# A change to a kernel

A Trainium2 kernel in raw Bass for eight cores. Each change is traced through the code before it is run; then its result is given, and at the end why.

## The inputs

From the reference program:

~~~python
kernel_name = 'mk_macaron_d1_jaxref_1024_383fa0'
~~~

The reference program's inputs, by name, type and shape, before any split over the cores:

~~~text
L0_attn_tokens: float32 [8, 2048, 1024]
L0_attn_Wq: float32 [1024, 1024]
L0_attn_bq: float32 [1024]
L0_attn_Wk: float32 [1024, 1024]
L0_attn_bk: float32 [1024]
L0_attn_Wv: float32 [1024, 1024]
L0_attn_bv: float32 [1024]
L0_attn_Wo: float32 [1024, 1024]
L0_attn_bo: float32 [1024]
L0_attn_dist_scale: float32 []
L0_attn_W1: float32 [1024, 4096]
L0_attn_b1: float32 [4096]
L0_attn_W2: float32 [4096, 1024]
L0_attn_b2: float32 [1024]
L0_attn_ln1_g: float32 [1024]
L0_attn_ln1_b: float32 [1024]
L0_attn_ln2_g: float32 [1024]
L0_attn_ln2_b: float32 [1024]
L0_ffn_Ws1: float32 [1024, 512]
L0_ffn_Ws2: float32 [512, 1024]
L0_ffn_W1: float32 [8, 1024, 512]
L0_ffn_W2: float32 [8, 512, 1024]
L0_ffn_Wr: float32 [1024, 8]
~~~

## The kernel

This version passes the check below. Parts that the changes do not touch are left out, as marked.

~~~python
import contextlib
import itertools
import numpy as np
import concourse.bass as bass
import concourse.mybir as mybir
from concourse.bass_utils import run_bass_kernel_spmd
F32 = mybir.dt.float32
BF16 = mybir.dt.bfloat16
I32 = mybir.dt.int32
AF = mybir.ActivationFunctionType
ALU = mybir.AluOpType
AX = mybir.AxisListType
T = 2048
D = 1024
NDC = 8
NE = 8
FE = 512
FF = 4096
NT = 16
WIDE = 3968
LN_EPS = 1e-5
VCOLS = 2048 + 15 * 1536
def vbase(uc):
    return 2048 + 1536 * (uc - 1) if uc else 0
def piece(w, r, c):
    return w[1024 * r:1024 * r + 1024, 512 * c:512 * c + 512].rearrange("(c p) f -> p c f", p=128)
def as8(a):
    return a.rearrange("p (c f) -> p c f", c=8)
class Seg:
    def __init__(self, tag):
        self.tag = tag
        self.steps = []
        self.ctr = {}
    def on(self, eng, fn, wait=(), inc=True):
        tok = None
        name = None
        if inc:
            name = self.tag + "_" + eng
            self.ctr[name] = self.ctr.get(name, 0) + 1
            tok = (name, self.ctr[name])
        self.steps.append((eng, fn, tuple(w for w in wait if w), (name, 1) if inc else None))
        return tok
    def dma(self, eng, sem, out, in_, wait=(), slow=False, transpose=False):
        name = self.tag + "_q" + sem
        prev = self.ctr.get(name, 0)
        self.ctr[name] = prev + 16
        w = [x for x in wait if x] + ([(name, prev)] if prev else [])
        if transpose:
            fn = lambda e: e.dma_start_transpose(out, in_)
        else:
            fn = lambda e: e.dma_start(out, in_, allow_slow_non_contiguous=slow)
        self.steps.append((eng, fn, tuple(w), (name, 16)))
        return (name, prev + 16)
    def all_tokens(self):
        return [(n, v) for n, v in self.ctr.items() if v > 0]
    def play(self, eng_name, eng, sems, seen):
        for (e, fn, waits, inc) in self.steps:
            if e != eng_name:
                continue
            for (s, v) in waits:
                if seen.get(s, 0) < v:
                    eng.wait_ge(sems[s], v)
                    seen[s] = v
            ins = fn(eng)
            if inc is not None:
                ins.then_inc(sems[inc[0]], inc[1])
class Kern:
    def __init__(self):
        self.nc = bass.Bass("TRN2", target_bir_lowering=False)
    def declare(self):
        nc = self.nc
        def din(name, shape, dtype=F32):
            return nc.dram_tensor(name, shape, dtype, kind="ExternalInput").ap()
        def dint(name, shape, dtype):
            return nc.dram_tensor(name, shape, dtype, kind="Internal").ap()
# ... lines 76 to 93 left out
        self.out_d = nc.dram_tensor("out", [T, D], F32, kind="ExternalOutput").ap()
# ... lines 95 to 103 left out
    def buffers(self, es):
        nc = self.nc
        sb = lambda name, shape, dtype: es.enter_context(nc.sbuf_tensor(name, shape, dtype))
# ... lines 107 to 127 left out
        self.PS = es.enter_context(nc.psum_tensor("PS", [128, 4096], F32))
# ... lines 129 to 156 left out
    def bank(self, i):
        return self.PS[:, 512 * i:512 * (i + 1)]
    def slot(self, k):
        return self.RG[:, 4096 * (k % 4):4096 * (k % 4 + 1)]
    def xnT1(self, dc, lo, n):
        return self.KT[:, T * dc + lo:T * dc + lo + n]
    def xnT2(self, dc, lo, n):
        c = 512 * dc + lo % 512
        return self.xnT2q(lo // 512)[:, c:c + n]
    def xnT2q(self, q):
        half = self.H1[:, :] if q < 2 else self.Y[:, :].bitcast(BF16)
        return half[:, 4096 * (q % 2):4096 * (q % 2) + 4096]
    def xnT2tile(self, i):
        return self.xnT2q(i // 4).rearrange("p (c t) -> p c t", c=8)[:, :, 128 * (i % 4):128 * (i % 4) + 128]
    def small(self):
        k = self.rk % 16
        self.rk += 1
        return [self.ring6[:, 6 * k + j:6 * k + j + 1] for j in range(6)]
    def small_mv(self):
        c = self.small()
        k = (self.rk - 1) % 16
        return c, self.ring6[:, 6 * k:6 * k + 2]
    def ln_stats(self, s, src, mv, wait):
        k = self.bk % 2
        self.bk += 1
        b = self.bns[k]
        s.on("vector", lambda e: e.bn_stats(b[:, 0:6], src[:, 0:512]), wait=list(wait) + [self.bns_done[k]])
        yield 0.69
        t = s.on("vector", lambda e: e.bn_stats(b[:, 6:12], src[:, 512:1024]))
        t = s.on("vector", lambda e: e.bn_aggr(mv, b[:, 0:12]), wait=[t])
        self.bns_done[k] = t
        self.t_stats = t
        yield 0.9
    def ln_rs(self, s, mv, rs, tmp, wait):
        t = s.on("scalar", lambda e: e.activation(tmp, mv[:, 1:2], AF.Ln, bias=LN_EPS, scale=1.0),
                 wait=list(wait) + [self.tok_consts])
        return s.on("scalar", lambda e: e.activation(rs, tmp, AF.Exp, bias=0.0, scale=-0.5), wait=[t])
    def ln_nm(self, s, mv, rs, nm, ng, t_rs):
        t = s.on("vector", lambda e: e.tensor_scalar_mul(ng, mv[:, 0:1], -1.0), wait=[self.t_stats])
        return s.on("scalar", lambda e: e.activation(nm, ng, AF.Identity, bias=0.0, scale=rs), wait=[t, t_rs])
    def mm(self, s, out, lhsT, rhs, first, last, wait=(), inc=False):
        return s.on("tensor", lambda e: e.matmul(out, lhsT, rhs, start=first, stop=last,
                                                 skip_group_check=True), wait=wait, inc=inc)
    def router(self, s, wait, k, mid=None):
# ... lines 201 to 205 left out
        def v(fn, w=()):
            last[0] = s.on("vector", fn, wait=[last[0]] + list(w))
            return last[0]
# ... lines 209 to 224 left out
        def table():
            v(lambda e: e.tensor_tensor(PR3, LT3, bc(self.v2), ALU.is_ge))
            v(lambda e: e.tensor_tensor(PR3, PR3, bc(self.rw), ALU.mult))
            v(lambda e: e.tensor_tensor(eq3, eq3, bc(self.rp1), ALU.mult))
            v(lambda e: e.tensor_add(self.PR, self.PR, self.eq1))
        return t, table
    def router_flag(self, s, t, bank_wait, k, ps):
        fm = self.fm[:, k:k + 1]
        tm = self.mm(s, ps[0:1, 0:1], fm, self.ones[:, 0:1], True, True,
                     wait=[t, self.tok_ones] + list(bank_wait), inc=True)
        return s.on("vector", lambda e: e.tensor_copy(self.flag[:, k:k + 1], ps[0:1, 0:1]), wait=[tm])
# ... lines 236 to 286 left out
        def tile_again(i, tmp, ta, st):
            mv = self.mv2[:, 2 * i:2 * i + 2]
            rs = self.rs2[:, i:i + 1]
            nm = self.nm2[:, i:i + 1]
            c = self.small()
            for _ in self.ln_stats(s, tmp, mv, [ta]):
                pass
            t = self.ln_rs(s, mv, rs, c[0], [self.t_stats])
            t = self.ln_nm(s, mv, rs, nm, c[1], t)
            sg = self.SG[:, 0:D]
            tx = s.on("scalar", lambda e: e.activation(sg, tmp, AF.Identity, bias=nm, scale=rs), wait=[t, st])
            return s.dma("sync", "tr", self.xnT2tile(i), sg, wait=[tx], transpose=True)
# ... lines 299 to 313 left out
        def load(lo, hi, eng="sync"):
            for i in range(lo, hi):
                x_tok.append(s.dma(eng, "x%d" % i, xs[i], self.x0_d[128 * i:128 * i + 128, :]))
# ... lines 317 to 354 left out
        def rows_stats(i, mv, c, wait):
            for _ in self.ln_stats(s, xs[i], mv, wait):
                pass
            return s.on("vector", lambda e: e.tensor_scalar_mul(c[1], mv[:, 0:1], -1.0), wait=[self.t_stats])
        def rows_out(i, mv, rs, nm, c, t):
            t = self.ln_rs(s, mv, rs, c[0], [t])
            t = s.on("scalar", lambda e: e.activation(nm, c[1], AF.Identity, bias=0.0, scale=rs), wait=[t])
            k = sk[0] % ns
            sk[0] += 1
            t = s.on("scalar", lambda e: e.activation(stag[k], xs[i], AF.Identity, bias=nm, scale=rs),
                     wait=[t, stag_free[k]])
            return k, t
        def stats1(i):
            c = self.small()
            half1[i] = c, rows_stats(i, self.mv1[:, 2 * i:2 * i + 2], c, [x_tok[i]])
        def apply1(i):
            c, t = half1[i]
            turned[i] = rows_out(i, self.mv1[:, 2 * i:2 * i + 2], c[2], c[3], c, t)
        def turn(i):
            k, t = turned[i]
            bk = 6 + i % 2
            ps = self.bank(bk).bitcast(BF16)
            for dc in range(NDC):
                tm = s.on("tensor", lambda e, dc=dc: e.transpose(
                    ps[:, 128 * dc:128 * dc + 128], stag[k][:, 128 * dc:128 * dc + 128], self.id[:, :]),
                    wait=[t, tid, bank_free[bk]] if dc == 0 else (), inc=dc == 7)
            stag_free[k] = tm
            turned[i] = tm
        def out1(i):
            bk = 6 + i % 2
            dst = self.KT[:, :].rearrange("p (c t) -> p c t", c=8)[:, :, 128 * i:128 * i + 128]
            src = self.bank(bk).bitcast(BF16).rearrange("p (c t) -> p c t", c=8)
            tr1[i] = s.on("vector", lambda e: e.tensor_copy(dst, src), wait=[turned[i]])
            bank_free[bk] = tr1[i]
# ... lines 389 to 410 left out
        def relu(j):
            b, fc = j // 4, j % 4
            bk, tm = ups[j]
            hf = self.AT[:, 2048 * (b % 2) + 512 * fc:2048 * (b % 2) + 512 * fc + 512]
            tr = s.on("scalar", lambda e: e.activation(hf, self.bank(bk), AF.Relu), wait=[tm, hs_free[b % 2]])
            bank_free[bk] = tr
            ups[j] = tr
        def square(j):
            b, fc = j // 4, j % 4
            hf = self.AT[:, 2048 * (b % 2) + 512 * fc:2048 * (b % 2) + 512 * fc + 512]
            th[b] = s.on("vector", lambda e: e.tensor_mul(hf, hf, hf), wait=[ups[j]])
            if fc == 3:
                bank_free[2] = s.on("vector", lambda e: e.tensor_copy(
                    self.LT[:, 32 * b:32 * b + 32], self.bank(2)[:, 0:32]), wait=[logits[b]])
# ... lines 425 to 439 left out
        def stats2(i):
            for dh in range(2):
                bk, tm = downs[i][dh]
                xh = xs[i][:, 512 * dh:512 * dh + 512]
                t = s.on("vector", lambda e, xh=xh, ps=self.bank(bk): e.scalar_tensor_tensor(
                    xh, ps, 0.5, xh, ALU.mult, ALU.add), wait=[tm])
                bank_free[bk] = t
            c = self.small()
            half2[i] = c, rows_stats(i, self.mv2[:, 2 * i:2 * i + 2], c, [t])
            spill[i] = s.dma("sync", "sp%d" % (i % 8), self.x1_d[128 * i:128 * i + 128, :], xs[i], wait=[t])
        def apply2(i):
            c, t = half2[i]
            k, tn = rows_out(i, self.mv2[:, 2 * i:2 * i + 2], self.rs2[:, i:i + 1], self.nm2[:, i:i + 1], c, t)
            tr2[i] = stag_free[k] = s.dma("sync", "tr%d" % k, self.xnT2tile(i), stag[k],
                                          wait=[tn, tdp[0] if i >= 8 else None], transpose=True)
            x_left[i] = [tn, spill[i]]
        def value(j):
            free = []
            a, e = vbase(j), vbase(j) + (2048 if j == 0 else 1536)
            for k in range(8):
                if a < 2048 * k + 2048 and 2048 * k < e:
                    free += x_left[k]
            if e > 16896:
                free += [st["up"]]
            if e > 20992:
                free += [st["down"]]
            return self.v_tile(s, j, free, [self.tok_ring[0], self.tok_ring[1], tr2[j]], bank_free)
        def table():
            ta = s.on("vector", lambda e: e.tensor_scalar_mul(self.ac, self.ac, -0.125), wait=[tds])
            tb = s.on("vector", lambda e: e.tensor_scalar_mul(self.nmb, self.ac, 2047.0), wait=[ta])
            tb = s.on("vector", lambda e: e.tensor_scalar(self.nmb, self.nmb, 0.0, -1.0, ALU.max, ALU.mult), wait=[tb])
            self.tok_bq = s.on("vector", lambda e: e.tensor_scalar_mul(self.bqc, self.bqc, 0.125), wait=[tcol])
            self.tok_bq = s.on("vector", lambda e: e.tensor_copy(self.wr[:, 64:72], self.bvc), wait=[tcol])
            tdp[0] = s.on("scalar", lambda e: e.activation(self.DP[:, :], wide, AF.Exp, bias=self.nmb, scale=self.ac),
                          wait=[tb, ta] + twds)
            self.tok_dp = tdp[0]
            trw = s.on("vector", lambda e: e.tensor_add(self.XT[0:1, :], self.XT[0:1, :], self.GC[0:1, 0:D]),
                       wait=[tr1a, tr1b])
            self.tok_row3 = s.dma("sync", "rc", self.rowc_d, self.XT[0:1, :], wait=[trw])
            self.tok_gc = s.dma("sync", "gc", self.GC.rearrange("p (r d) -> p r d", r=2),
                                self.rows_d[4:6, :].unsqueeze(0).broadcast_to([128, 2, D]), wait=[trw])
        T1, UP, DOWN, ROW2, VAL = 2, 6, 11, 12, 17
        for k in range(16 + VAL):
            v = value(k - VAL) if 0 <= k - VAL else iter(())
            on = lambda lag: 0 <= k - lag < 16
            if on(T1):
                turn(k - T1)
            if on(UP + 1):
                relu(k - UP - 1)
            if on(ROW2):
                stats2(k - ROW2)
            if on(0):
                stats1(k)
            if on(UP + 1):
                square(k - UP - 1)
            if on(T1):
                out1(k - T1)
            if on(1):
                apply1(k - 1)
            if on(UP):
                up((k - UP) // 4, (k - UP) % 4)
            next(v, None)
            if on(ROW2 + 1):
                apply2(k - ROW2 - 1)
            if on(DOWN):
                down(k - DOWN)
            next(v, None)
            if k == 16:
                table()
            if k - ROW2 - 1 == 11:
                self.tok_ring[2] = s.dma("gpsimd", "r2", as8(self.slot(2)), piece(self.Wk_d, 0, 0),
                                         wait=x_left[8] + x_left[9])
            if k - ROW2 - 1 == 15:
                self.tok_ring[3] = s.dma("gpsimd", "r3", as8(self.slot(3)), piece(self.Wq_d, 0, 0),
                                         wait=x_left[10] + x_left[11] + [tr2[15]])
                self.tok_wk1 = s.dma("gpsimd", "wk1", as8(self.HT[:, :]), piece(self.Wk_d, 0, 1),
                                     wait=x_left[12] + x_left[13])
                tflag, table_pr = self.router(s, [bank_free[2]], 0)
                table_pr()
            if k - VAL == 14:
                self.tok_flag1 = bank_free[2] = self.router_flag(s, tflag, [bank_free[2]], 0, self.bank(2))
        self.tok_qz = s.on("gpsimd", lambda e: e.memset(self.QP[:, 0:2048], 0.0), wait=x_left[14] + x_left[15])
        self.tok_gb = s.dma("sync", "gb", self.GB, self.rowc_d.broadcast_to([128, D]),
                            wait=[self.tok_row3] + x_left[15])
        self.tr2 = tr2
        self.spill = spill
        self.stag_free = stag_free
        self.bank_free = bank_free
        self.tok_moe_pe = st["down"]
    def v_tile(self, s, j, free, ready, bank_free):
        lo, step = vbase(j), 256 if j == 0 else 192
        tile = self.VV[:, lo:lo + 8 * step].rearrange("p (q c) -> p q c", c=step)
        to = s.on("gpsimd", lambda e: e.memset(tile[:, :, 64:step - 64], 1.0), wait=free)
        for hh in range(2):
            bk = 6 + hh
            w = self.slot(hh).rearrange("p (c f) -> p c f", c=8)
            for dc in range(NDC):
                tm = self.mm(s, self.bank(bk), self.xnT2(dc, 128 * j, 128), w[:, dc, :], dc == 0, dc == 7,
                             wait=ready + [bank_free[bk]] if dc == 0 else (), inc=dc == 7)
            dst = self.VV[:, lo + 4 * step * hh:lo + 4 * step * hh + 4 * step].rearrange(
                "p (q r c) -> p q r c", q=4, c=64)[:, :, 0:step // 64:step // 64 - 1, :]
            src = self.bank(bk).rearrange("p (q r c) -> p q r c", q=4, r=2)
            t = s.on("scalar", lambda e, dst=dst, src=src: e.activation(dst, src, AF.Identity, bias=0.0, scale=1.0),
                     wait=[tm] + list(free))
            bank_free[bk] = t
            if hh == 0:
                yield
        self.tok_v_pe = tm
        if j == 0:
            for h in range(1, 16):
                o = 256 * (h // 2) + 128 * (h % 2)
                to = s.on("gpsimd", lambda e, h=h, o=o: e.memset(self.VV[0:h, o:o + 128], 0.0),
                          wait=[t, to] if h == 1 else ())
        self.tok_v = [t, to]
    def chunk_list(self):
        out = [("Wq1", None, None)]
        for tb in range(4):
            out += [(("wo", tb, 0), self.wcWo[0], "wo0"), (("wo", tb, 1), self.wcWo[1], "wo1")]
            out += [(("ga", tb), self.rows_d[0:2, :], "ga")]
            for fh in range(2):
                out += [(("w1", tb, fg), self.wcW1[fg], "w1%d" % fg) for fg in range(4 * fh, 4 * fh + 4)]
                out += [(("w2", tb, dh, fq), self.wcW2[dh, fq], "w2%d%d" % (dh, fq))
                        for dh in range(2) for fq in (2 * fh, 2 * fh + 1)]
            out += [(("s1", tb), self.wcS1, "s1"), (("s2", tb), self.wcS2, "s2")]
        return out
    def ring_load(self, s, freed_by):
        if self.ring_next >= len(self.chunks):
            return
        name, src, kind = self.chunks[self.ring_next]
        k = self.ring_next + 4
        self.ring_next += 1
        dst = self.slot(k)
        sem = "r%d" % (k % 4)
        if kind is None:
            tok = s.dma("gpsimd", "rq", as8(dst), piece(self.Wq_d, 0, 1), wait=[freed_by])
        elif kind == "ga":
            tok = s.dma("sync", sem, dst.bitcast(F32).rearrange("p (r d) -> p r d", r=2),
                        src.unsqueeze(0).broadcast_to([128, 2, D]), wait=[freed_by])
        else:
            tok = s.dma("sync", sem, dst, src, wait=[freed_by, self.tok_wc[kind]])
        self.piece[name] = (k, tok)
    def fill_bank(self):
        k = self.fk % len(self.fbanks)
        self.fk += 1
        return self.fbanks[k]
    def w_piece(self, which, p):
        if which == "k":
            src, tok = (self.slot(2), self.tok_ring[2]) if p < 4 else (self.HT[:, :], self.tok_wk1)
        else:
            src, tok = (self.slot(3), self.tok_ring[3]) if p < 4 else (self.slot(4), self.piece["Wq1"][1])
        c = 128 * (p % 4)
        return src.rearrange("p (c f) -> p c f", c=8)[:, :, c:c + 128], tok
    def proj(self, s, which, p, tq):
        w, tokw = self.w_piece(which, p)
        bk = self.fill_bank()
        ps = self.bank(bk)
        tm = None
        for dc in range(NDC):
            tm = self.mm(s, ps, w[:, dc, :], self.xnT2(dc, 512 * tq, 512), dc == 0, dc == 7,
                         wait=[tokw, self.bank_free[bk]] + self.tr2[4 * tq:4 * tq + 4] if dc == 0 else (),
                         inc=dc == 7)
            if dc < 7:
                yield 1
        if which == "k":
            t = s.on("scalar", lambda e: e.activation(
                self.KT[:, T * p + 512 * tq:T * p + 512 * tq + 512], ps, AF.Identity,
                bias=self.bkc[:, p:p + 1], scale=1.0), wait=[tm, self.tok_cols, self.tok_moe_pe])
            self.bank_free[bk] = t
            self.tok_k[p] = t
        elif tq == 0:
            for hh in range(2):
                lo = 64 * hh
                t = s.on("scalar", lambda e, lo=lo, hh=hh: e.activation(
                    self.q_of(p, hh)[lo:lo + 64, :], ps[lo:lo + 64, :], AF.Identity,
                    bias=self.bqc[lo:lo + 64, p:p + 1], scale=0.125),
                    wait=[tm, self.tok_bq, self.tok_qz, self.q_used.get(p - 2)])
            self.bank_free[bk] = t
            self.tok_q[(0, p)] = [t]
        else:
            k = self.qk % 4
            self.qk += 1
            st = self.SG[:, 512 * k:512 * k + 512]
            t = s.on("vector", lambda e: e.tensor_scalar(
                st, ps, 0.125, self.bqc[:, p:p + 1], ALU.mult, ALU.add), wait=[tm, self.tok_bq] + self.qst[k])
            self.bank_free[bk] = t
            self.qst[k] = [s.dma("sync", "qs%d" % k, self.q_d[tq, p], st, wait=[t])]
            self.tok_qd[(tq, p)] = self.qst[k][0]
        if which == "k" and tq == 3 and p == 3:
            self.ring_load(s, tm)
        if which == "q" and tq == 3 and p == 3:
            self.tok_wq0_last = tm
        if which == "q" and tq == 1 and p == 7:
            self.ring_load(s, tm)
        self.tok_xn2_last = tm
        yield 1
    def out_row(self, s):
        tl = s.dma("sync", "ra2", self.XT[0:1, :], self.rows_d[2:3, :], wait=[self.tok_row3])
        toks = []
        for dh in range(2):
            kk, tw = self.piece[("wo", 0, dh)]
            w = self.slot(kk).rearrange("p (c f) -> p c f", c=8)
            bk = self.fill_bank()
            ps = self.bank(bk)
            for p in range(8):
                tm = self.mm(s, ps[0:1, :], self.wr[:, 64 + p:65 + p], w[:, p, :], p == 0, p == 7,
                             wait=[tw, self.bank_free[bk], self.tok_bq] if p == 0 else (), inc=p == 7)
                if p < 7:
                    yield 1
            xh = self.XT[0:1, 512 * dh:512 * dh + 512]
            t = s.on("vector", lambda e, xh=xh, ps=ps: e.tensor_add(xh, ps[0:1, :], xh), wait=[tm, tl])
            self.bank_free[bk] = t
            toks.append(t)
            yield 1
        f = self.XT[0:1, :]
        hi = [self.XT[32 * j:32 * j + 1, 0:512].bitcast(BF16) for j in range(1, 4)]
        td = []
        for j in range(3):
            t = s.on("vector", lambda e, j=j: e.tensor_copy(hi[j], f), wait=toks)
            for dh in range(2):
                td.append(s.dma("sync", "bo%d" % dh, self.bo6[3 * dh + j:3 * dh + j + 1, :],
                                hi[j][:, 512 * dh:512 * dh + 512], wait=[t]))
            if j < 2:
                toks = [s.on("vector", lambda e, j=j: e.tensor_sub(f, f, hi[j]), wait=[t])]
        self.tok_bo6 = td[-2:]
        self.tok_xt_free = td[-2:]
        self.ring_load(s, self.tok_wq0_last)
    def proj_stream(self, s):
        for p in range(1, 8):
            for tq in range(4):
                yield from self.proj(s, "k", p, tq)
            yield from self.proj(s, "q", p, 0)
            if p < 7:
                for tq in range(1, 4):
                    yield from self.proj(s, "q", p - 1, tq)
        yield from self.out_row(s)
        for tq, p in ((2, 6), (3, 6), (2, 7), (3, 7)):
            yield from self.proj(s, "q", p, tq)
        self.put("proj_y", self.tok_xn2_last)
        for p in (6, 7):
            yield from self.proj(s, "q", p, 1)
        self.put("proj")
    def v_weights(self, uc, h):
        o = 256 * (h // 2) + 128 * (h % 2) if uc == 0 else vbase(uc) + 192 * (h // 2) + 64 * (h % 2)
        return self.VV[:, o:o + 128]
    def q_of(self, p, hh):
        return self.QP[:, 1024 * (p % 2) + 512 * hh:1024 * (p % 2) + 512 * hh + 512]
    def unit_scores(self, s, n):
        tb, p, uc = n // 128, (n // 16) % 8, n % 16
        sl = n % 2
        po = self.PS[:, 1024 * sl:1024 * sl + 1024]
        for hh in range(2):
            tm = self.mm(s, po[:, 512 * hh:512 * hh + 512], self.KT[:, T * p + 128 * uc:T * p + 128 * uc + 128],
                         self.q_of(p, hh), True, True,
                         wait=self.slot_free[sl] + [self.tok_k[p]] + self.tok_q[(tb, p)] if hh == 0 else (),
                         inc=hh == 1)
        k = n % 4
        eb = self.EB[:, 1024 * k:1024 * k + 1024]
        te = s.on("scalar", lambda e: e.activation(eb, po, AF.Exp, bias=-12.0, scale=1.0),
                  wait=[tm, self.e_free[k], self.tok_consts])
        self.slot_free[sl] = [te]
        off = 1920 + 512 * tb - 128 * uc
        dp = self.DP[:, off:off + 512].unsqueeze(1).broadcast_to([128, 2, 512])
        eb3 = eb.rearrange("p (h t) -> p h t", h=2)
        self.tok_p[k] = s.on("vector", lambda e: e.tensor_tensor(eb3, eb3, dp, ALU.mult), wait=[te, self.tok_dp])
        if uc < 15:
            return
        g = 8 * tb + p
        self.q_used[g] = tm
        if 8 <= g + 2 < 32:
            tb2, p2 = (g + 2) // 8, (g + 2) % 8
            toks = []
            for hh in range(2):
                lo = 64 * hh
                toks.append(s.dma("sync", "ql%d" % hh, self.q_of(p2, hh)[lo:lo + 64, :],
                                  self.q_d[tb2, p2, lo:lo + 64, :], wait=[tm, self.tok_qd[(tb2, p2)]]))
            self.tok_q[(tb2, p2)] = toks
    def unit_pv(self, s, n):
        tb, p, uc = n // 128, (n // 16) % 8, n % 16
        k = n % 4
        tm = None
        for hh in range(2):
            tm = self.mm(s, self.bank(4 + hh), self.v_weights(uc, 2 * p + hh),
                         self.EB[:, 1024 * k + 512 * hh:1024 * k + 512 * hh + 512], uc == 0, uc == 15,
                         wait=[self.tok_p[k]] + self.tok_v + ([self.bank_free[4], self.bank_free[5]] if uc == 0 else [])
                         if hh == 0 else (), inc=hh == 1)
        self.e_free[k] = tm
        if uc < 15:
            return
        a, b = self.bank(4), self.bank(5)
        RT = self.RT
        s.on("scalar", lambda e: e.activation(RT[0:64, :], a[64:128, :], AF.Ln, bias=1e-30, scale=1.0),
             wait=[tm, self.tok_rtfree])
        t = s.on("scalar", lambda e: e.activation(RT[64:128, :], b[0:64, :], AF.Ln, bias=1e-30, scale=1.0))
        t = s.on("scalar", lambda e: e.activation(RT[:, :], RT[:, :], AF.Exp, bias=0.0, scale=-1.0), wait=[t])
        for hh, ps in ((0, a), (1, b)):
            lo = 64 * hh
            tv = s.on("vector", lambda e, lo=lo, ps=ps: e.tensor_tensor(
                self.AT[lo:lo + 64, 512 * p:512 * p + 512], ps[lo:lo + 64, :], RT[lo:lo + 64, :], ALU.mult),
                wait=[t, self.tok_wo_last])
            self.bank_free[4 + hh] = tv
        self.tok_rtfree = tv
        if p == 7:
            self.put(("at", tb), tv)
    def put(self, key, tok=None):
        self.done[key] = (self.now, tok)
    def need(self, key, lag=0):
        while key not in self.done or self.now < self.done[key][0] + lag * self.lagging:
            yield 0
        return
    def tok(self, key):
        return self.done[key][1]
    def row_stage(self):
        k = self.stk % 2
        self.stk += 1
        return k, self.SG[:, D * k:D * k + D]
    def post_rows(self, s, b):
        if b == 0:
            yield from self.need("proj_y")
            self.y_free = [self.tok("proj_y")] * 4
        Y = [self.Y[:, D * k:D * k + D] for k in range(4)]
        HTt = self.HT[:, :].rearrange("p (c t) -> p c t", c=8)
        gb = self.GB
        for tt in range(4):
            i = 4 * b + tt
            if b:
                yield from self.need(("out", b - 1, tt))
            self.put(("x1", b, tt), s.dma("sync", "y%d" % tt, Y[tt], self.x1_d[128 * i:128 * i + 128, :],
                                          wait=[self.y_free[tt], self.spill[i]]))
        while ("ga", b) not in self.piece:
            yield 0
        ga = self.slot(self.piece[("ga", b)][0]).bitcast(F32)
        tga = self.piece[("ga", b)][1]
        if b == 0:
            yield from self.need("proj")
            self.ht_free = [self.tok_xn2_last]
            self.stag_free = [self.qst[0] + self.qst[1], self.qst[2] + self.qst[3]]
        rss = [None] * 4
        for tt in range(4):
            yield from self.need(("wo", b, tt), 1)
            c, mv = self.small_mv()
            yield from self.ln_stats(s, Y[tt], mv, [self.tok(("wo", b, tt))])
            tst = self.t_stats
            t = s.on("vector", lambda e, tt=tt, mv=mv: e.scalar_tensor_tensor(
                Y[tt], Y[tt], mv[:, 0:1], ga[:, 0:D], ALU.subtract, ALU.mult), wait=[tst, tga])
            yield 1.28
            trs = self.ln_rs(s, mv, c[2], c[3], [tst])
            rss[tt] = c[2]
            yield 0
            k, sg = self.row_stage()
            tx = s.on("vector", lambda e, tt=tt, rs=c[2], sg=sg: e.scalar_tensor_tensor(
                sg, Y[tt], rs, ga[:, D:2 * D], ALU.mult, ALU.add), wait=[trs, t] + self.stag_free[k])
            tr = s.dma("sync", "tr%d" % k, HTt[:, :, 128 * tt:128 * tt + 128], sg,
                       wait=[tx] + self.ht_free, transpose=True)
            self.stag_free[k] = [tr]
            self.put(("xt1", b, tt), tr)
            yield 1.28
        tga_last = tx
        for tt in range(4):
            t = s.on("vector", lambda e, tt=tt: e.scalar_tensor_tensor(
                Y[tt], Y[tt], rss[tt], gb, ALU.mult, ALU.add), wait=[tx, self.tok_gb])
            yield 1.28
        self.ring_load(s, tga_last)
        self.put(("fin", b), t)
        gc = self.GC
        XT = [self.XT[:, :]] * 4
        txs = [None] * 4
        if b < 3:
            txs[0] = self.x1_again(s, b, 0, XT[0], self.tok_xt_free)
        else:
            XT = [self.KT[:, 2 * D * k:2 * D * k + 2 * D].bitcast(F32) for k in range(4)]
            for tt in range(4):
                t = self.x1_again(s, b, tt, XT[tt], [self.q_used[31]])
                txs[tt] = s.on("vector", lambda e, x=XT[tt]: e.tensor_add(x, x, gc[:, D:2 * D]),
                               wait=[t, self.tok_gc])
                yield 1.22
        late = None
        for tt in range(5):
            if tt < 4:
                yield from self.need(("y", b, tt), 1)
                c, mv = self.small_mv()
                yield from self.ln_stats(s, Y[tt], mv, [self.tok(("y", b, tt))])
                t = s.on("vector", lambda e, tt=tt, mv=mv: e.scalar_tensor_tensor(
                    Y[tt], Y[tt], mv[:, 0:1], gc[:, 0:D], ALU.subtract, ALU.mult), wait=[self.t_stats, self.tok_gc])
                yield 1.28
                trs = self.ln_rs(s, mv, c[2], c[3], [self.t_stats])
            if late is not None:
                self.ln3_out(s, b, HTt, *late)
            if tt == 4:
                break
            if b < 3:
                txs[tt] = s.on("vector", lambda e, x=XT[tt]: e.tensor_add(x, x, gc[:, D:2 * D]),
                               wait=[txs[tt], self.tok_gc])
                yield 1.22
            t = s.on("vector", lambda e, tt=tt, rs=c[2]: e.scalar_tensor_tensor(
                Y[tt], Y[tt], rs, XT[tt], ALU.mult, ALU.add), wait=[trs, t, txs[tt]])
            if b == 3:
                pass
            elif tt < 3:
                txs[tt + 1] = self.x1_again(s, b, tt + 1, XT[0], [t])
            else:
                self.tok_xt_free = [t]
            yield 1.28
            c, mv = self.small_mv()
            yield from self.ln_stats(s, Y[tt], mv, [t])
            t = s.on("vector", lambda e, c=c, mv=mv: e.tensor_scalar_mul(c[5], mv[:, 0:1], -1.0), wait=[self.t_stats])
            late = tt, Y[tt], c, mv, t
            if not self.lagging:
                self.ln3_out(s, b, HTt, *late)
                late = None
        yield 0
    def ln3_out(self, s, b, HTt, tt, y, c, mv, t):
        rs, nm = c[2], c[3]
        trs = self.ln_rs(s, mv, rs, c[4], [t])
        t = s.on("scalar", lambda e: e.activation(nm, c[5], AF.Identity, bias=0.0, scale=rs), wait=[trs])
        k, sg = self.row_stage()
        t = s.on("scalar", lambda e: e.activation(sg, y, AF.Identity, bias=nm, scale=rs),
                 wait=[t] + self.stag_free[k])
        tr = s.dma("sync", "tr%d" % k, HTt[:, :, 128 * tt:128 * tt + 128], sg, wait=[t, self.tok_ffn1], transpose=True)
        self.stag_free[k] = [tr]
        self.put(("xn3", b, tt), tr)
    def x1_again(self, s, b, tt, dst, wait):
        i = 4 * b + tt
        return s.dma("sync", "xt" if b < 3 else "xt%d" % tt, dst, self.x1_d[128 * i:128 * i + 128, :], wait=wait)
    def post_fill(self, s, b):
        Y = [self.Y[:, D * k:D * k + D] for k in range(4)]
        pieces = self.piece
        yield from self.need(("at", b), 4)
        for tt in range(4):
            i = 4 * b + tt
            yield from self.need(("x1", b, tt), 3)
            for dh in range(2):
                kk, tw = pieces[("wo", b, dh)]
                bk = self.fill_bank()
                ps = self.bank(bk)
                w = as8(self.slot(kk))
                for p in range(8):
                    self.mm(s, ps, self.AT[:, 512 * p + 128 * tt:512 * p + 128 * tt + 128], w[:, p, :],
                            p == 0, False, wait=[tw, self.bank_free[bk], self.tok(("at", b))] if p == 0 else ())
                    yield 1
                tm = self.mm(s, ps, self.sel[:, 128 * dh:128 * dh + 128], self.bo6[:, :], False, True,
                             wait=self.tok_bo6 + [self.tok_sel], inc=True)
                yh = Y[tt][:, 512 * dh:512 * dh + 512]
                t = s.on("vector", lambda e, yh=yh, ps=ps, i=i: e.scalar_tensor_tensor(
                    yh, yh, self.rs2[:, i:i + 1], ps, ALU.mult, ALU.add), wait=[tm, self.tok(("x1", b, tt))])
                self.bank_free[bk] = t
                if dh == 1:
                    self.put(("wo", b, tt), t)
                yield 1
        self.tok_wo_last = tm
        self.put(("wo_all", b))
        self.ring_load(s, tm)
        self.ring_load(s, tm)
        tdown = None
        for fh in range(2):
            th = None
            order = [(fg, fc, 0, 512) for fg in range(4 * fh, 4 * fh + 4) for fc in range(4)]
            if fh == 0:
                order = [(fg, fc, lo, 256) for lo in (0, 256) for fg in (0, 1, 2) for fc in range(4)] + order[12:]
            for fg, fc, lo, nn in order:
                if fh == 0 and fc == 0:
                    last = (lo + nn) // 128 - 1
                    yield from self.need(("xt1", b, last), 3)
                    tr = [self.tok(("xt1", b, tt)) for tt in range(last + 1)]
                kk, tw = pieces[("w1", b, fg)]
                w = as8(self.slot(kk))
                bk = self.fill_bank()
                ps = self.bank(bk)[:, 0:nn]
                for dc in range(NDC):
                    tm = self.mm(s, ps, w[:, dc, 128 * fc:128 * fc + 128], self.HT[:, 512 * dc + lo:512 * dc + lo + nn],
                                 dc == 0, dc == 7, wait=[tw, self.bank_free[bk]] + tr if dc == 0 else (), inc=dc == 7)
                    if dc < 7 and (nn == 512 or dc % 2):
                        yield 1
                g = 4 * fg + fc
                hf = self.H1[:, 512 * (g % 16) + lo:512 * (g % 16) + lo + nn]
                th = s.on("scalar", lambda e, g=g, ps=ps, hf=hf: e.activation(
                    hf, ps, AF.Relu, bias=self.b1c[:, g:g + 1], scale=1.0),
                    wait=[tm, self.tok_cols, tdown])
                self.bank_free[bk] = th
                yield 1
                if fc == 3 and lo + nn == 512:
                    yield from self.need(("fin", b))
                    self.ring_load(s, tm)
            self.tok_ffn1 = tm
            order = [(dh, tt) for dh in range(2) for tt in range(4)]
            if fh == 1:
                order = [(dh, tt) for tt in range(4) for dh in range(2)]
            for dh, tt in order:
                bk = self.fill_bank()
                ps = self.bank(bk)
                for g in range(16):
                    kk, tw = pieces[("w2", b, dh, 2 * fh + g // 8)]
                    w = as8(self.slot(kk))
                    tm = self.mm(s, ps, self.H1[:, 512 * g + 128 * tt:512 * g + 128 * tt + 128], w[:, g % 8, :],
                                 g == 0, g == 15,
                                 wait=([tw] if g % 8 == 0 else []) + ([self.bank_free[bk], th] if g == 0 else []),
                                 inc=g % 8 == 7)
                    if tt == 3 and g % 8 == 7:
                        self.ring_load(s, tm)
                    if g < 15:
                        yield 1
                yh = Y[tt][:, 512 * dh:512 * dh + 512]
                t = s.on("vector", lambda e, yh=yh, ps=ps: e.tensor_add(yh, ps, yh), wait=[tm, self.tok(("fin", b))])
                self.bank_free[bk] = t
                if fh == 1 and dh == 1:
                    self.put(("y", b, tt), t)
                yield 1
            tdown = tm
        k1, ts1 = pieces[("s1", b)]
        k2, ts2 = pieces[("s2", b)]
        w1 = as8(self.slot(k1))
        w2 = self.slot(k2).rearrange("p (c f) -> p c f", c=4)
        wr = as8(self.wr[:, 0:64])
        hs = self.H1[:, 0:2048]
        for lo, hi in ((0, 2), (2, 4)) if b < 3 else ((0, 2), (2, 3), (3, 4)):
            yield from self.need(("xn3", b, hi - 1), 3)
            tr = [self.tok(("xn3", b, tt)) for tt in range(hi)]
            nn = 128 * (hi - lo)
            for fc in range(4):
                bk = self.fill_bank()
                ps = self.bank(bk)[:, 0:nn]
                for dc in range(NDC):
                    c = 512 * dc + 128 * lo
                    tm = self.mm(s, ps, w1[:, dc, 128 * fc:128 * fc + 128], self.HT[:, c:c + nn],
                                 dc == 0, dc == 7, wait=[ts1, self.bank_free[bk]] + tr if dc == 0 else (), inc=dc == 7)
                    if dc < 7 and dc % 2:
                        yield 1
                hf = hs[:, 512 * fc + 128 * lo:512 * fc + 128 * lo + nn]
                t = s.on("scalar", lambda e, hf=hf, ps=ps: e.activation(hf, ps, AF.Relu), wait=[tm])
                self.bank_free[bk] = t
                th = s.on("vector", lambda e, hf=hf: e.tensor_mul(hf, hf, hf), wait=[t])
                yield 1
            if hi == 4:
                self.ring_load(s, tm)
            bk = self.fill_bank()
            for tt in range(lo, hi):
                for dc in range(NDC):
                    tm = self.mm(s, self.bank(bk)[:, 8 * tt:8 * tt + 8],
                                 self.HT[:, 512 * dc + 128 * tt:512 * dc + 128 * tt + 128], wr[:, dc, :],
                                 dc == 0, dc == 7, wait=[self.bank_free[bk]] if dc == 0 else (), inc=dc == 7)
                    if dc % 4 == 3:
                        yield 1
            tlt = self.bank_free[bk] = s.on("vector", lambda e, bk=bk, lo=lo, hi=hi: e.tensor_copy(
                self.LT[:, 32 * b + 8 * lo:32 * b + 8 * hi], self.bank(bk)[:, 8 * lo:8 * hi]), wait=[tm])
            if hi == 4:
                tx = s.dma("sync", "xn3", self.xn3_d.rearrange("p (c t) -> p c t", c=8)[:, :, 512 * b:512 * b + 512],
                           self.HT[:, :].rearrange("p (c t) -> p c t", c=8), wait=tr)
                self.ht_free = [tm, tx]
            for tt in range(lo, hi):
                outs = []
                for dh in range(2):
                    bk = self.fill_bank()
                    ps = self.bank(bk)
                    for fc in range(4):
                        tm = self.mm(s, ps, hs[:, 512 * fc + 128 * tt:512 * fc + 128 * tt + 128],
                                     w2[:, fc, 512 * dh:512 * dh + 512], fc == 0, fc == 3,
                                     wait=[ts2, th, self.bank_free[bk]] if fc == 0 else (), inc=fc == 3)
                        if fc < 3:
                            yield 1
                    outs.append((bk, tm))
                    if 4 * b + tt < 15:
                        self.moe_out(s, b, tt, dh, *outs[dh])
                    yield 1
            if 4 * b + tt == 15:
                tflag, table = self.router(
                    s, [tlt], 1, lambda: [self.moe_out(s, b, tt, dh, *outs[dh]) for dh in range(2)])
                bk = self.fill_bank()
                self.tok_flag2 = self.router_flag(s, tflag, [self.bank_free[bk]], 1, self.bank(bk))
                self.bank_free[bk] = self.tok_flag2
                table()
        self.ring_load(s, tm)
    def moe_out(self, s, b, tt, dh, bk, tm):
        y = self.Y[:, D * tt:D * tt + D]
        yh = y[:, 512 * dh:512 * dh + 512]
        t = s.on("vector", lambda e: e.scalar_tensor_tensor(yh, self.bank(bk), 0.5, yh, ALU.mult, ALU.add), wait=[tm])
        self.bank_free[bk] = t
        if dh:
            i = 4 * b + tt
            self.y_free[tt] = s.dma("sync", "o%d" % tt, self.out_d[128 * i:128 * i + 128, :], y, wait=[t])
            self.put(("out", b, tt))
    def phase_b(self, s):
        self.bank_free = list(self.bank_free)
        self.fk = 0
        self.fbanks = [6, 7]
        self.qk = 0
        self.stk = 0
        self.ring_next = 0
        self.now = 0
        self.lagging = 1
        self.done = {}
        self.piece = {}
        self.chunks = self.chunk_list()
        sf = self.stag_free
        self.qst = [[sf[0]], [sf[0]], [sf[1]], [sf[1]]]
        self.e_free = sf[2:6]
        self.tok_k = {}
        self.tok_q = {}
        self.q_used = {}
        self.tok_qd = {}
        bf = self.bank_free
        self.slot_free = [[bf[0], bf[1]], [bf[2], bf[3]]]
        self.tok_p = [None] * 4
        self.tok_rtfree = None
        self.tok_wo_last = self.tok_moe_pe
        wc = {}
        self.tok_wc = wc
        for tq in range(4):
            for _ in self.proj(s, "k", 0, tq):
                pass
        for _ in self.proj(s, "q", 0, 0):
            pass
        s.on("gpsimd", lambda e: e.nop(), wait=[self.tok_k[0]], inc=False)
        self.ring_load(s, self.tok_v_pe)
        order = [("wo%d" % dh, as8(self.wcWo[dh]), piece(self.Wo_d, 0, dh)) for dh in range(2)]
        for fh in range(2):
            order += [("w1%d" % fg, as8(self.wcW1[fg]), piece(self.W1a_d, 0, fg)) for fg in range(4 * fh, 4 * fh + 4)]
            order += [("w2%d%d" % (dh, fq), as8(self.wcW2[dh, fq]), piece(self.W2a_d, fq, dh))
                      for dh in range(2) for fq in (2 * fh, 2 * fh + 1)]
        order += [("s1", as8(self.wcS1), self.Ws1_d.rearrange("(c p) f -> p c f", p=128)),
                  ("s2", self.wcS2.rearrange("p (c f) -> p c f", c=4), self.Ws2_d.rearrange("(c p) f -> p c f", p=128))]
        for i, (name, dst, src) in enumerate(order):
            wc[name] = s.dma("gpsimd", "c%d" % (i % 2), dst, src)
        self.ring_load(s, self.tok_v_pe)
        fills = itertools.chain(self.proj_stream(s), *[self.post_fill(s, b) for b in range(4)])
        rows = itertools.chain(*[self.post_rows(s, b) for b in range(4)])
        sizes = [8 * 59 + 16] + [72 + 512 + 64 + 8] * 3
        row_t = 0.0
        left = 0
# ... lines 1067 to 1111 left out
        while key is None or key not in self.done:
# ... lines 1113 to 1122 left out
    def build(self):
# ... lines 1124 to 1146 left out
        for seg in (A, G1, B, G2):
            for name in seg.ctr:
                sems[name] = es.enter_context(nc.semaphore(name))
        block = es.enter_context(nc.Block())
        def whole(eng_name):
            def body(eng):
                seen = {}
                A.play(eng_name, eng, sems, seen)
                self.branch(eng_name, eng, sems, seen, self.tok_flag1, 0, A.all_tokens(), G1)
                B.play(eng_name, eng, sems, seen)
                self.branch(eng_name, eng, sems, seen, self.tok_flag2, 1, A.all_tokens() + B.all_tokens(), G2)
                if eng_name == "sync":
                    for (sn, v) in B.all_tokens():
                        if "_q" in sn:
                            eng.wait_ge(sems[sn], v)
            return body
# ... lines 1163 to 1168 left out
        return nc
    def branch(self, eng_name, eng, sems, seen, tok, k, before, seg):
        if seen.get(tok[0], 0) < tok[1]:
            eng.wait_ge(sems[tok[0]], tok[1])
            seen[tok[0]] = tok[1]
        val = eng.value_load(self.flag[0:1, k:k + 1].bitcast(I32))
        with eng.If(val != 0):
# ... lines 1176 to 1183 left out
def build_nc():
    return Kern().build()
_WIDE_CONST = None
def _consts():
    global _WIDE_CONST
    if _WIDE_CONST is None:
        pcol = np.arange(128, dtype=np.float32)[:, None]
        j = np.arange(WIDE, dtype=np.float32)[None, :]
        _WIDE_CONST = np.abs(pcol - (j - 1920.0)).astype(np.float32)
    return {"widea": _WIDE_CONST, "ident": np.eye(128, dtype=np.float32),
            "sel": np.repeat(np.arange(2)[None, :] == np.arange(6)[:, None] // 3, 128, axis=1).astype(np.float32)}
def kernel(**inputs):
    n = 8
    toks = np.ascontiguousarray(inputs["L0_attn_tokens"])
    def r(name):
        return np.ascontiguousarray(inputs[name])
# ... lines 1200 to 1215 left out
    for c in range(n):
        m = dict(shared)
        m["x0"] = np.ascontiguousarray(toks[c])
        in_maps.append(m)
    res = run_bass_kernel_spmd(nc, in_maps, core_ids=list(range(n)))
    return np.stack([res.results[c]["out"] for c in range(n)], axis=0)
~~~

## The check

Each version is built for the chip and then run in the instruction-level simulator with its race detector on. The run must end, and the outputs must be finite and agree with the reference within bounds. A version can fail by a data race, a semaphore race, a deadlock, NaN or inf, wrong values, a read of memory that it has not written, or a refusal by the build. The simulator fills memory that was never written with NaN and refuses most reads of bytes that still belong to an earlier tile.

## Change 1, to the kernel above

~~~diff
--- before.py
+++ after.py
@@ -650,6 +650,11 @@
             self.bank_free[bk] = t
             toks.append(t)
             yield 1
+        self.put("row_sum", toks)
+        self.ring_load(s, self.tok_wq0_last)
+    def out_row_pieces(self, s):
+        yield from self.need("row_sum")
+        toks = self.tok("row_sum")
         f = self.XT[0:1, :]
         hi = [self.XT[32 * j:32 * j + 1, 0:512].bitcast(BF16) for j in range(1, 4)]
         td = []
@@ -658,11 +663,13 @@
             for dh in range(2):
                 td.append(s.dma("sync", "bo%d" % dh, self.bo6[3 * dh + j:3 * dh + j + 1, :],
                                 hi[j][:, 512 * dh:512 * dh + 512], wait=[t]))
+            yield 0.75
             if j < 2:
                 toks = [s.on("vector", lambda e, j=j: e.tensor_sub(f, f, hi[j]), wait=[t])]
+                yield 1.25
         self.tok_bo6 = td[-2:]
         self.tok_xt_free = td[-2:]
-        self.ring_load(s, self.tok_wq0_last)
+        self.put("row")
     def proj_stream(self, s):
         for p in range(1, 8):
             for tq in range(4):
@@ -754,6 +761,7 @@
         return k, self.SG[:, D * k:D * k + D]
     def post_rows(self, s, b):
         if b == 0:
+            yield from self.out_row_pieces(s)
             yield from self.need("proj_y")
             self.y_free = [self.tok("proj_y")] * 4
         Y = [self.Y[:, D * k:D * k + D] for k in range(4)]
@@ -863,6 +871,8 @@
     def post_fill(self, s, b):
         Y = [self.Y[:, D * k:D * k + D] for k in range(4)]
         pieces = self.piece
+        if b == 0:
+            yield from self.need("row")
         yield from self.need(("at", b), 4)
         for tt in range(4):
             i = 4 * b + tt
~~~

### Trace

1. The diff, hunk by hunk.
- Hunk 1: `out_row` ends after the two `tensor_add`s, with `put("row_sum", toks)` and `ring_load(s, self.tok_wq0_last)` moved up. The tail becomes the generator `out_row_pieces`. Touches `XT[0:1]`, `done`, ring slot 3.
- Hunk 2: yields 0.75 and 1.25 inside the `j` loop; the old `ring_load` is replaced by `put("row")`. Touches `hi[j]`, `bo6`, semaphores `bo0`, `bo1`, `tok_bo6`, `tok_xt_free`.
- Hunk 3: `post_rows` at b=0 runs `out_row_pieces` first, so these instructions move from the fills stream to the rows stream.
- Hunk 4: `post_fill` at b=0 needs `"row"`.
No operand, shape or allocation changes.

2. The loop that advances `fills` and `rows` (lines 1067 to 1122) is left out. The yielded values 0, 0.75 and 1.25 are of the kind `post_rows` already yields (0, 0.69, 0.9, 1.22, 1.28).

3. Can the `need` calls form a cycle at build time? `"row_sum"` is put by `out_row` in `proj_stream`, which has no `need` before it. `"row"` is put by rows after needing only `"row_sum"`. `post_fill(0)` needs `"row"`, then `("at",0)`. Rows next need `"proj_y"`, also put by `proj_stream` before `post_fill`. The chain runs row_sum → row → post_fill with no back edge. `need` has lag 0 here, so `now < done[0]` is false once the key exists. `tok("row_sum")` returns the list `toks`, and `wait=toks` takes a list of two tokens.

4. Does the moved `ring_load` change the chunk order? Calls so far: phase_b twice (Wq1 k=4, wo00 k=5), `proj k tq=3 p=3` (wo01 k=6), then `out_row` (("ga",0), k=7, slot 3). The old tail had no yield and no `ring_load`, so the index is still 3. Slot 3 held Wq piece 0, and the wait `tok_wq0_last` (q, tq=3, p=3, emitted in the p=4 trip) covers its last reader. The sync queue now issues this DMA before the `bo` DMAs; its wait is a tensor token that is recorded earlier and does not depend on them.

5. Can a runtime deadlock arise from the new order? Every token is created by `s.on` or `s.dma` before any later step names it. All waits therefore point backwards in one list of steps, and each engine plays that list in order, so no cycle exists. Counters are assigned at emission, so values follow the new order.

6. The pieces loop by hand. Let a0, a1 be the two adds.
- j=0: copy into `hi[0]` (partition 32) waits a0, a1. DMAs bo0→16 and bo1→16 fill `bo6` rows 0 and 3. `tensor_sub(f, f, hi[0])` waits the copy.
- j=1: the copy waits the sub. DMAs wait prev 16 and reach 32, rows 1 and 4. The sub waits the copy.
- j=2: the copy waits the second sub. DMAs reach 48, rows 2 and 5.
`td[-2:]` is (bo0,48), (bo1,48). `prev` chains each semaphore with one DMA in flight, so 48 implies all three landed. The yields remove none of these waits.

7. Who else touches `XT` or `bo6` while the pieces are spread out? `x1_again` writes `XT[0]` waiting `self.tok_xt_free`; it lies later in the same `post_rows(0)` generator, so the attribute is set by then. Both tokens at 48 follow the j=2 copy, which follows all subs and all reads of `hi`. `bo6` is read by `mm(..., self.bo6[:, :], wait=self.tok_bo6 + [self.tok_sel])` in `post_fill`; `need("row")` ensures `tok_bo6` holds the final pair before that list is built. For b≥1 it is the same pair. `unit_scores`, `unit_pv` and `proj` name neither buffer.

8. New vector neighbours. `tensor_sub(f, f, hi[j])` has SBUF inputs at partition 0 and at 32 or 64, different quadrants. The Trainium skill, "VectorE: DVE Perf Modes", gives a trn2 hang when a later unheld instruction B without a wait reads its second input in the same quadrant as `hi[j]`. After the yield, the possible neighbours are three.
- The `eb3` multiply: its second input `dp` spans all 128 partitions, so it shares the quadrant. After the sub, R[SBUF]=0 and W[SBUF]=0, and its inputs `eb3` and `dp` start in quadrant 0, so by the model it is not held. This is exposure on the chip.
- `proj`'s `tensor_scalar` reads PSUM and has no second SBUF tensor input.
- `unit_pv`'s multiply has one SBUF tensor input.

9. Does step 8 end the simulated run? The Trainium skill describes the hang as silicon behaviour under a model and does not say that a simulator or the builder enforces it for raw code. The operands themselves are unchanged and already build. The data dependences of the sub stay closed by `wait=[t]` and `wait=toks`. The exposure is possible, not certain: it depends on the interleaving in the omitted loop.

10. Does the delay shift other orderings? Rows reach `need("proj_y")` possibly later, and `post_fill` may start later. Both only postpone emission of steps whose waits are tokens fetched after their `need`. `self.y_free` is still set before `post_rows` uses it, and `moe_out` comes much later.

11. Weighing. No access loses its ordering, no semaphore has two DMAs in flight, and values are computed by the same instructions. The riskiest moved access is the `bo6` read in `post_fill`, closed by `need("row")` with `wait=self.tok_bo6`. The remaining doubt is the cross-quadrant sub next to the `eb3` multiply, a possible hang or refusal. The version is expected to pass.

Verdict before the run: it passes the check (chance of passing: 77 in 100).

### Result

The version failed with a data race.

~~~text
RaceCondition: Serialization hazard (Vector (DVE) instruction with SBUF inputs in different quadrants then Vector (DVE) read through the second SBUF read interface): the earlier instruction is DVE instruction #373 and engine DVE is only synchronized with DVE instructions through #372 when the current instruction issues; the earlier instruction's two SBUF tensor inputs start in different quadrants (groups of 32 partitions), the current one has two SBUF tensor inputs or may run in a two-port perf mode (trn2: and reads a quadrant of the earlier one's second input), and the engine does not wait until it is empty before any instruction after the earlier one, the current one included: it can hang.
Earlier instruction:
I-16522 : DVE TensorTensor out=[dt.float32@XT_set:[[1024, 1], [1, 1024]]] in=[dt.float32@XT_set:[[1024, 1], [1, 1024]], dt.bfloat16@XT_set+65536:[[2048, 1], [1, 1024]]] op=AluOpType.subtract  update:S[b_vector]++1
Current instruction:
I-16524 : DVE TensorTensor out=[dt.bfloat16@EB_set+1024:[[4096, 128], [1, 1024]]] in=[dt.bfloat16@EB_set+1024:[[4096, 128], [1, 1024]], dt.bfloat16@DP_set+1792:[[3968, 128], [0, 2], [1, 512]]] op=AluOpType.mult  update:S[b_vector]++1
~~~

## Trying a fix

Step 8 found this exposure: I-16522 is the j=0 subtract (`XT_set+65536` is partition 32), I-16524 the `eb3` multiply reading `DP_set`. `yield 1.25` admits it before the next copy's wait. A Vector wait on the subtract, before that yield, closes it and keeps the spreading.

~~~diff
--- before.py
+++ after.py
@@ -667,4 +667,5 @@
             if j < 2:
                 toks = [s.on("vector", lambda e, j=j: e.tensor_sub(f, f, hi[j]), wait=[t])]
+                s.on("vector", lambda e: e.nop(), wait=toks, inc=False)
                 yield 1.25
         self.tok_bo6 = td[-2:]
~~~

After each subtract the Vector queue now waits for its completion before any interleaved instruction, for j=0 and j=1 alike. The nop adds no count, and `seen` drops only the next copy's then redundant wait. The wait points backwards, so it cannot deadlock. The residual risks are a Vector nop, printed only for gpsimd, and a later fault hidden by this stop; both look small, since the buffers' other waits are unchanged. Chance of passing: 90 in 100.

The patched version passed the check.

The pass confirms that a Vector wait on the subtraction ends the exposure in the simulator; the patched version was not run on a chip. It cures the fault and keeps both yields and the interleaving. The next Vector instruction after each subtraction now waits for it, as the copy did before the change. The wait for j=1 stands on the same reasoning, but no run tested it alone. No other printed place needs the same mend.

## Why change 1 failed

The Trainium skill, "VectorE: DVE Perf Modes", supplies the rule: on trn2 a subtraction like this one can hang with a later unheld instruction that reads a shared quadrant through the second interface, unless a wait on the subtraction, an explicit DRAIN or a held instruction comes between. Before the change the next Vector instruction was `tensor_copy(hi[j], f)` with `wait=toks`, and that wait closed the pair. By this model a chip can hang here too.

The trace in hindsight. Step 8 found the pair and the rule: "This is exposure on the chip." Step 9 set it aside by treating the detector as unlikely to know the rule, and by taking the closed data dependences of the subtraction as enough. The run shows that the race detector reports it.

"Possible, not certain" is true of the printed lines, since the loop that interleaves the streams is left out; the message shows that the interleaving happens. The printed lines do make it likely: `unit_scores` emits the multiply for every unit, without a wait on a Vector token, and `yield 1.25` opens a gap after both subtractions.

Step 6's "The yields remove none of these waits" is true but misses the effect. The copy's `wait=toks` protected the subtraction only because nothing was emitted between the two. The patched version puts a wait on the same token ahead of the gap.

The ring slots of step 4 and the semaphore values of step 6 recount correctly. Step 4's "no `ring_load`" holds only for the old tail before its last line, which is the call that moved. Step 7's clause that the j=2 copy follows "all reads of `hi`" is wrong for the `bo` DMAs, which that copy does not wait for. Its conclusion still stands, because `bo0` and `bo1` at 48 mean that all of those DMAs have landed.

To carry over. When a yield or reordering lets other VectorE work in after an instruction whose two SBUF inputs start in different quadrants, check that a wait on it, an explicit DRAIN or a held instruction still comes before, or at, the first VectorE instruction that reads a quadrant of its second input through the second read interface. An exposed pair found this way counts against a pass, since the race detector reports it.
